# A change to a kernel

A Trainium2 kernel in Tile for eight cores. Each change is traced through the code before it is run; then its result is given, and at the end why.

## The inputs

From the reference program:

~~~python
kernel_name = 'mk_xattn_seq_d1_seqx_r2_ee4a18'
~~~

The reference program's inputs, by name, type and shape, before any split over the cores:

~~~text
x: bfloat16 [32, 512, 512]
ctx_1024: bfloat16 [32, 77, 512]
L0_xattn_norm_w: bfloat16 [512]
L0_xattn_Wq: bfloat16 [512, 512]
L0_xattn_Wkv: bfloat16 [1024, 512]
L0_xattn_Wo: bfloat16 [512, 512]
~~~

## The kernel

This version passes the check below.

~~~python
import numpy as np
import concourse.bass as bass
import concourse.tile as tile
from concourse import mybir
from concourse.libnrt import (
    PhysicalAddress,
    get_dma_mask_from_physical,
    logical_to_physical_core_id,
)
BF = mybir.dt.bfloat16
F32 = mybir.dt.float32
ALU = mybir.AluOpType
ACT = mybir.ActivationFunctionType
ET = mybir.EngineType
NB = 4
T = 512
D = 512
S = 77
H = 16
HD = 32
G = 4
SCALE = 1.0 / float(np.sqrt(HD))
EPS = 1e-6
def input_shard_spec():
    return {}
def _tables():
    half = HD // 2
    inv = 1.0 / 10000.0 ** (np.arange(half, dtype=np.float64) / half)
    freq = np.concatenate([inv, inv])
    fr = np.tile(freq, 4)
    c = np.arange(T)
    t = 4 * (c % 128) + c // 128
    ang = fr[:, None] * t[None, :]
    kk = np.arange(S)
    angk = fr[:, None] * kk[None, :]
    R = np.zeros((HD, HD))
    for d in range(half):
        R[d, d + half] = -1.0
        R[d + half, d] = 1.0
    Rb = np.kron(np.eye(4), R)
    cols = [
        np.eye(128),
        Rb.T,
        Rb,
        np.ones((128, 32)),
        np.cos(angk),
        np.sin(angk),
        np.cos(ang),
        np.sin(ang),
    ]
    return np.concatenate(cols, axis=1).astype(np.float32)
def kernel(tc: tile.TileContext, ins: dict, outs: list) -> None:
    nc = tc.nc
    x, ctx = ins["x"], ins["ctx_1024"]
    nw, wq, wkv, wo = (ins["L0_xattn_" + n] for n in ("norm_w", "Wq", "Wkv", "Wo"))
    out = outs[0]
    import ml_dtypes
    tab_np = _tables().astype(ml_dtypes.bfloat16)
    tab_d = nc.inline_tensor(tab_np, name="rope_tables")
    NT = tab_np.shape[1]
    pid = nc.sync.partition_id()
    from contextlib import ExitStack
    with ExitStack() as st:
        const = st.enter_context(tc.sbuf_pool(name="const", bufs=1))
        work = st.enter_context(tc.sbuf_pool(name="work", bufs=2))
        ps_s = st.enter_context(tc.psum_pool(name="ps_s", bufs=1))
        ps = st.enter_context(tc.psum_pool(name="ps", bufs=1))
        recv = const.tile([128, 7, NB, 4 * D], BF, name="recv")
        NK = 416 + 2 * S
        tab = const.tile([128, NK], BF, name="tab")
        tabq = const.tile([128, 2 * T], BF, name="tabq")
        ident = tab[:, 0:128]
        RbT = tab[:, 128:256]
        ones = tab[:, 384:416]
        cosk = tab[:, 416 : 416 + S]
        sink = tab[:, 416 + S : 416 + 2 * S]
        cosq = tabq[:, 0:T]
        sinq = tabq[:, T : 2 * T]
        x_sb = const.tile([128, NB, 4, D], BF, name="x_sb")
        ctx_sb = work.tile([S, NB, D], BF, name="ctx_sb", bufs=1)
        nw_sb = const.tile([128, 4], BF, name="nw_sb")
        nwf = const.tile([128, 4], F32, name="nwf")
        ss = const.tile([128, NB, 4], F32, name="ss")
        rr = const.tile([128, NB, 4], F32, name="rr")
        warm = const.tile([128, T], BF, name="warm")
        mhalf = const.tile([128, 4], F32, name="mhalf")
        ctxT = [const.tile([128, 4, S], BF, name=f"ctxT{i}") for i in range(NB)]
        K1 = [const.tile([128, G, S], BF, name=f"K1_{i}") for i in range(NB)]
        K2 = [const.tile([128, G, S], BF, name=f"K2_{i}") for i in range(NB)]
        V = [const.tile([S, D], BF, name=f"V{b}") for b in range(NB)]
        wT = {n: const.tile([128, 4, D], BF, name="w" + n) for n in "kqvo"}
        raw = {}
        wsrc = {"k": wkv[0:D, :], "q": wq, "v": wkv[D : 2 * D, :], "o": wo}
        def load_w(eng, nm):
            raw[nm] = work.tile([128, 4, D], BF, name="raw", bufs=2)
            eng.dma_start(out=raw[nm][:], in_=wsrc[nm].rearrange("(n p) d -> p n d", p=128))
        def load_x(b, th=None):
            js = slice(0, 4) if th is None else slice(2 * th, 2 * th + 2)
            nc.sync.dma_start(
                out=x_sb[:, b, js, :],
                in_=x[bass.ds(pid * NB + b, 1)].rearrange("o (p j) d -> p (o j) d", j=4)[:, js, :],
            )
        nc.scalar.dma_start(out=tab[:], in_=tab_d[:, 0:NK])
        load_w(nc.scalar, "k")
        with nc.allow_non_contiguous_dma(reason="512 norm weights"):
            nc.scalar.dma_start(out=nw_sb[:], in_=nw.rearrange("(k p) -> p k", p=128))
        nc.sync.dma_start(
            out=ctx_sb[:],
            in_=ctx[bass.ds(pid * NB, NB)].rearrange("b s d -> s b d"),
        )
        load_x(0, 0)
        load_w(nc.sync, "q")
        nc.sync.dma_start(out=tabq[:], in_=tab_d[:, NK : NK + 2 * T])
        load_x(0, 1)
        va, ac = nc.vector, nc.scalar
        rot = ["m0", "m1", "m2", "m3"]
        cnt = [0]
        lim = [4]
        def bank(shape, dt):
            t = ps.tile(shape, dt, name=rot[cnt[0] % lim[0]])
            cnt[0] += 1
            return t
        def copy(eng, o_, i_):
            if eng is nc.scalar:
                eng.copy(out=o_, in_=i_)
            else:
                eng.tensor_copy(out=o_, in_=i_)
        def w_trans(nm, k, eng):
            pt = bank([128, D], BF)
            for n in range(4):
                nc.tensor.transpose(pt[:, n * 128 : (n + 1) * 128], raw[nm][:, n, k * 128 : (k + 1) * 128], ident)
            if nm == "q":
                if eng is nc.scalar:
                    nc.scalar.activation(out=wT[nm][:, k, :], in_=pt[:], func=ACT.Copy, scale=nwf[:, k : k + 1])
                else:
                    nc.vector.tensor_scalar(out=wT[nm][:, k, :], in0=pt[:], scalar1=nwf[:, k : k + 1], scalar2=None, op0=ALU.mult)
            else:
                copy(eng, wT[nm][:, k, :], pt[:])
        def ctx_trans(b, eng):
            pt = bank([128, 4, 128], BF)
            for k in range(4):
                nc.tensor.transpose(pt[:, k, 0:S], ctx_sb[:, b, k * 128 : (k + 1) * 128], ident[0:S, 0:S])
            copy(eng, ctxT[b][:], pt[:, :, 0:S])
        KB, RB = {}, {}
        def key_mm(b, eng):
            pk = bank([128, G, S], F32)
            for g in range(G):
                for k in range(4):
                    nc.tensor.matmul(pk[:, g, :], lhsT=wT["k"][:, k, g * 128 : (g + 1) * 128], rhs=ctxT[b][:, k, :], start=k == 0, stop=k == 3)
            KB[b] = work.tile([128, G, S], BF, name="kb")
            copy(eng, KB[b][:], pk[:])
        def key_rot(b, eng):
            pr = bank([128, G, S], F32)
            nc.tensor.matmul(pr[:], lhsT=RbT, rhs=KB[b][:], start=True, stop=True)
            RB[b] = work.tile([128, G, S], BF, name="rb")
            copy(eng, RB[b][:], pr[:])
        def key_rope(b, e):
            kb, rb = KB[b], RB[b]
            ta = work.tile([128, G, S], BF, name="kta")
            tb = work.tile([128, G, S], BF, name="ktb")
            cb, sb = (t.unsqueeze(1).to_broadcast([128, G, S]) for t in (cosk, sink))
            mul, add, sub = ALU.mult, ALU.add, ALU.subtract
            e.tensor_tensor(out=K1[b][:], in0=kb[:], in1=cb, op=mul)
            e.tensor_tensor(out=K2[b][:], in0=kb[:], in1=sb, op=mul)
            e.tensor_tensor(out=ta[:], in0=rb[:], in1=sb, op=mul)
            e.tensor_tensor(out=tb[:], in0=rb[:], in1=cb, op=mul)
            e.tensor_tensor(out=K1[b][:], in0=K1[b][:], in1=ta[:], op=add)
            e.tensor_tensor(out=K2[b][:], in0=K2[b][:], in1=tb[:], op=sub)
        def values(b, eng):
            pv = bank([S, D], F32)
            for k in range(4):
                nc.tensor.matmul(pv[:], lhsT=ctxT[b][:, k, :], rhs=wT["v"][:, k, :], start=k == 0, stop=k == 3)
            copy(eng, V[b][:], pv[:])
        def square(b, j, eng):
            if eng is nc.scalar:
                junk = work.tile([128, D], BF, name="junkA", bufs=1)
                eng.activation(out=junk[:], in_=x_sb[:, b, j, :], func=ACT.Square, accum_out=ss[:, b, j : j + 1])
            elif eng is nc.gpsimd:
                junk = work.tile([128, D], F32, name="junkP", bufs=1)
                eng.tensor_tensor(out=junk[:], in0=x_sb[:, b, j, :], in1=x_sb[:, b, j, :], op=ALU.mult)
                eng.tensor_reduce(out=ss[:, b, j : j + 1], in_=junk[:], axis=mybir.AxisListType.X, op=ALU.add)
            else:
                junk = work.tile([128, D], BF, name="junkV", bufs=1)
                eng.scalar_tensor_tensor(out=junk[:], in0=x_sb[:, b, j, :], scalar=1.0, in1=x_sb[:, b, j, :], op0=ALU.mult, op1=ALU.mult, accum_out=ss[:, b, j : j + 1])
        def rstat(b, th):
            js = slice(2 * th, 2 * th + 2)
            nc.gpsimd.tensor_scalar(out=rr[:, b, js], in0=ss[:, b, js], scalar1=1.0 / D, scalar2=EPS, op0=ALU.mult, op1=ALU.add)
            nc.gpsimd.tensor_tensor(out=rr[:, b, js], in0=rr[:, b, js], in1=mhalf[:, 0:2], op=ALU.pow)
        xT, oT, y, AB, PP, RD = {}, {}, {}, {}, {}, {}
        HT = T // 2
        XN = {}
        def x_norm(hb, jj):
            b, th = divmod(hb, 2)
            j = 2 * th + jj
            XN[hb, jj] = work.tile([128, D], BF, name="xn")
            nc.vector.tensor_scalar(out=XN[hb, jj][:], in0=x_sb[:, b, j, :], scalar1=rr[:, b, j : j + 1], scalar2=None, op0=ALU.mult)
        def x_trans(hb, jj, eng):
            b, th = divmod(hb, 2)
            j = 2 * th + jj
            if jj == 0:
                xT[hb] = work.tile([128, 4, HT], BF, name="xT")
            xn = XN.pop((hb, jj))
            pt = bank([128, 4, 128], BF)
            for k in range(4):
                nc.tensor.transpose(pt[:, k, :], xn[:, k * 128 : (k + 1) * 128], ident)
            copy(eng, xT[hb][:, :, jj * 128 : (jj + 1) * 128], pt[:])
        def q_proj(u):
            hb, gp = divmod(u, 2)
            th = hb % 2
            pq = bank([128, 2, HT], F32)
            for gg in range(2):
                g = 2 * gp + gg
                for k in range(4):
                    nc.tensor.matmul(pq[:, gg, :], lhsT=wT["q"][:, k, g * 128 : (g + 1) * 128], rhs=xT[hb][:, k, :], start=k == 0, stop=k == 3)
            A = work.tile([128, 2, HT], BF, name="A")
            B = work.tile([128, 2, HT], BF, name="B")
            for t_, tb in ((A, cosq), (B, sinq)):
                w = tb[:, th * HT : (th + 1) * HT].unsqueeze(1).to_broadcast([128, 2, HT])
                nc.vector.tensor_tensor(out=t_[:], in0=pq[:], in1=w, op=ALU.mult)
            AB[u] = (A, B)
        def scores(u):
            hb, gp = divmod(u, 2)
            b = hb // 2
            sc = ps_s.tile([S, 4, 2, HT], F32, name="sc")
            for gg in range(2):
                for Kx, Q, first in ((K1, AB[u][0], True), (K2, AB[u][1], False)):
                    for h in range(4):
                        r = slice(32 * h, 32 * h + 32)
                        nc.tensor.matmul(sc[:, h, gg, :], lhsT=Kx[b][r, 2 * gp + gg, :], rhs=Q[r, gg, :], start=first, stop=not first)
            P = work.tile([S, 4, 2, HT], BF, name="P")
            nc.scalar.activation(out=P[:], in_=sc[:], func=ACT.Exp, scale=SCALE)
            PP[u] = P
        def dennum(u):
            hb, gp = divmod(u, 2)
            b = hb // 2
            P = PP.pop(u)
            den = ps.tile([128, 2, HT], F32, name="m2")
            num = ps.tile([128, 2, HT], F32, name="m3")
            for h in range(4):
                r = slice(32 * h, 32 * h + 32)
                nc.tensor.matmul(den[r], lhsT=ones[0:S, :], rhs=P[:, h], start=True, stop=True, tile_position=(0, 32 * h))
            for gg in range(2):
                for h in range(4):
                    r = slice(32 * h, 32 * h + 32)
                    c0 = (2 * gp + gg) * 128 + 32 * h
                    nc.tensor.matmul(num[r, gg, :], lhsT=V[b][:, c0 : c0 + 32], rhs=P[:, h, gg, :], start=True, stop=True, tile_position=(0, 32 * h))
            nc.scalar.activation(out=den[:], in_=den[:], func=ACT.Ln)
            rden = work.tile([128, 2, HT], BF, name="rden")
            nc.scalar.activation(out=rden[:], in_=den[:], func=ACT.Exp, scale=-1.0)
            RD[u] = (num, rden)
        def o_mult(u):
            hb, gp = divmod(u, 2)
            if gp == 0:
                oT[hb] = work.tile([128, G, HT], BF, name="oT")
            num, rden = RD.pop(u)
            nc.vector.tensor_tensor(out=oT[hb][:, 2 * gp : 2 * gp + 2, :], in0=num[:], in1=rden[:], op=ALU.mult)
        PO = {}
        def w_mm(hb, jj, gs):
            if gs[0] == 0:
                PO[hb, jj] = bank([128, D], F32)
            for g in gs:
                nc.tensor.matmul(PO[hb, jj][:], lhsT=oT[hb][:, g, jj * 128 : (jj + 1) * 128], rhs=wT["o"][:, g, :], start=g == 0, stop=g == 3)
        def w_add(hb, jj):
            b, th = divmod(hb, 2)
            if jj == 0:
                y[hb] = work.tile([128, 2, D], BF, name="y")
            nc.vector.tensor_tensor(out=y[hb][:, jj, :], in0=PO.pop((hb, jj))[:], in1=x_sb[:, b, 2 * th + jj, :], op=ALU.add)
        def ship(cc, hb):
            b, th = divmod(hb, 2)
            f = slice(th * 2 * D, (th + 1) * 2 * D)
            sem = cc.sems[hb]
            def dst_rows(bb):
                return out[bb].rearrange("(p j) d -> p j d", j=4)[:, 2 * th : 2 * th + 2, :]
            for arm in tc.SwitchCoreId([ET.Pool, ET.SP], n=128):
                rank = arm.logical % 8
                base = arm.logical - rank
                if rank:
                    dst = logical_to_physical_core_id(base, arm.node_id_4)
                    pa = PhysicalAddress.from_phys(dst, node_id=arm.node_id_4)
                    cc.remote_dma(
                        recv[:, rank - 1, b, f],
                        y[hb][:].rearrange("p j d -> p (j d)"),
                        remote_sem=sem,
                        pid=pa.pnc,
                        routing_id=pa.rid,
                        dma_engine_mask=get_dma_mask_from_physical(int(arm), dst),
                    )
                else:
                    if hb == 0:
                        cc.wait_entry_barrier(synchronizes=[recv[:]])
                    nc.sync.dma_start(out=dst_rows(b), in_=y[hb][:])
                    inc = 0
                    for r in range(1, 8):
                        src = logical_to_physical_core_id(base + r, arm.node_id_4)
                        inc += bin(get_dma_mask_from_physical(src, int(arm))).count("1")
                    cc.wait_inc(sem, inc, acquire=[recv[:, :, b, f]])
                    for r in range(1, 8):
                        nc.sync.dma_start(
                            out=dst_rows(r * NB + b),
                            in_=recv[:, r - 1, b, f].rearrange("p (j d) -> p j d", j=2),
                        )
        def heat(n):
            for _ in range(n):
                nc.tensor.matmul(hot[:], lhsT=warm[:, 0:128], rhs=warm[:], start=True, stop=True)
        sqe = nc.scalar
        NH = 2 * NB
        NU = 2 * NH
        with tc.collective(replica_groups=[list(range(8))], shared_outs=[recv[:]], sems=NH) as cc, \
                tc.manual_schedule(engines={ET.PE, ET.Activation, ET.DVE, ET.Pool}):
            nc.vector.memset(warm[:], 0.0)
            nc.gpsimd.memset(mhalf[:], -0.5)
            nc.scalar.preload_act_table_set("natural_log_exp_and_others")
            hot = ps_s.tile([128, T], F32, name="sc")
            heat(9)
            for k in range(4):
                w_trans("k", k, (va, ac)[k % 2])
            ctx_trans(0, ac)
            load_w(nc.sync, "v")
            heat(2)
            key_mm(0, ac)
            square(0, 0, va)
            square(0, 1, ac)
            rstat(0, 0)
            key_rot(0, ac)
            nc.vector.tensor_copy(out=nwf[:], in_=nw_sb[:])
            heat(2)
            for k in range(4):
                w_trans("q", k, (va, ac)[k % 2])
            x_norm(0, 0)
            x_norm(0, 1)
            x_trans(0, 0, ac)
            x_trans(0, 1, va)
            load_x(1)
            load_w(nc.sync, "o")
            for b in range(2, NB):
                load_x(b)
            heat(1)
            key_rope(0, va)
            q_proj(0)
            square(0, 2, ac)
            square(0, 3, ac)
            rstat(0, 1)
            x_norm(1, 0)
            heat(3)
            lim[0] = 2
            for s in range(NU + 3):
                if 2 <= s < NU + 2:
                    o_mult(s - 2)
                if s < NU:
                    scores(s)
                if s + 2 < NU:
                    x_trans(*divmod(s + 2, 2), va)
                if s == 0:
                    for k in range(4):
                        w_trans("v", k, va)
                if s + 1 < NU:
                    q_proj(s + 1)
                if s == 0:
                    values(0, va)
                if 1 <= s <= NU:
                    dennum(s - 1)
                if s == 2:
                    for k in range(4):
                        w_trans("o", k, (va, ac)[k % 2])
                w = s - 3
                if 0 <= w < NU:
                    hb, jj = divmod(w, 2)
                    w_mm(hb, jj, range(G))
                    w_add(hb, jj)
                if s % 4 == 1 and s < 12:
                    b = s // 4 + 1
                    ctx_trans(b, va)
                    key_mm(b, va)
                if s % 4 == 2 and s < 12:
                    b = s // 4 + 1
                    key_rot(b, va)
                    key_rope(b, nc.gpsimd)
                if s % 4 == 3 and s < 12:
                    values(s // 4 + 1, va)
                if s + 3 < NU:
                    x_norm(*divmod(s + 3, 2))
                for i in range(4, 16):
                    if s == max(i - 5 if i % 2 == 0 else i - 5, 0):
                        square(*divmod(i, 4), sqe)
                        if i % 2:
                            rstat(i // 4, i % 4 // 2)
                if 0 <= w < NU and w % 2:
                    ship(cc, w // 2)
~~~

## The check

Each version is built for the chip and then run in the instruction-level simulator with its race detector on. The run must end, and the outputs must be finite and agree with the reference within bounds. A version can fail by a data race, a semaphore race, a deadlock, NaN or inf, wrong values, a read of memory that it has not written, or a refusal by the build. The simulator fills memory that was never written with NaN and refuses most reads of bytes that still belong to an earlier tile. Tile gives a tile its slot at its first write; tiles of one tag take their slots in the order in which the code first writes them, while other ready work may be reordered; a deadlock over slots is found when the kernel is built.

## Change 1, to the kernel above

~~~diff
--- before.py
+++ after.py
@@ -255,22 +255,23 @@
             num, rden = RD.pop(u)
             nc.vector.tensor_tensor(out=oT[hb][:, 2 * gp : 2 * gp + 2, :], in0=num[:], in1=rden[:], op=ALU.mult)
         PO = {}
-        def w_mm(hb, jj, gs):
-            if gs[0] == 0:
-                PO[hb, jj] = bank([128, D], F32)
+        def w_mm(hb, jj, gs, new=True):
+            if gs[0] == 0 and new:
+                PO[hb, jj] = bank([128, D], F32)[:]
             for g in gs:
-                nc.tensor.matmul(PO[hb, jj][:], lhsT=oT[hb][:, g, jj * 128 : (jj + 1) * 128], rhs=wT["o"][:, g, :], start=g == 0, stop=g == 3)
+                nc.tensor.matmul(PO[hb, jj], lhsT=oT[hb][:, g, jj * 128 : (jj + 1) * 128], rhs=wT["o"][:, g, :], start=g == 0, stop=g == 3)
         def w_add(hb, jj):
             b, th = divmod(hb, 2)
             if jj == 0:
                 y[hb] = work.tile([128, 2, D], BF, name="y")
-            nc.vector.tensor_tensor(out=y[hb][:, jj, :], in0=PO.pop((hb, jj))[:], in1=x_sb[:, b, 2 * th + jj, :], op=ALU.add)
-        def ship(cc, hb):
+            nc.vector.tensor_tensor(out=y[hb][:, jj, :], in0=PO.pop((hb, jj)), in1=x_sb[:, b, 2 * th + jj, :], op=ALU.add)
+        def ship(cc, hb, jj, nj, slot):
             b, th = divmod(hb, 2)
-            f = slice(th * 2 * D, (th + 1) * 2 * D)
-            sem = cc.sems[hb]
+            j0 = 2 * th + jj
+            f = slice(j0 * D, (j0 + nj) * D)
+            sems = cc.sems[2 * slot : 2 * slot + 2]
             def dst_rows(bb):
-                return out[bb].rearrange("(p j) d -> p j d", j=4)[:, 2 * th : 2 * th + 2, :]
+                return out[bb].rearrange("(p j) d -> p j d", j=4)[:, j0 : j0 + nj, :]
             for arm in tc.SwitchCoreId([ET.Pool, ET.SP], n=128):
                 rank = arm.logical % 8
                 base = arm.logical - rank
@@ -279,8 +280,8 @@
                     pa = PhysicalAddress.from_phys(dst, node_id=arm.node_id_4)
                     cc.remote_dma(
                         recv[:, rank - 1, b, f],
-                        y[hb][:].rearrange("p j d -> p (j d)"),
-                        remote_sem=sem,
+                        y[hb][:, jj : jj + nj].rearrange("p j d -> p (j d)"),
+                        remote_sem=sems[rank // 4],
                         pid=pa.pnc,
                         routing_id=pa.rid,
                         dma_engine_mask=get_dma_mask_from_physical(int(arm), dst),
@@ -288,24 +289,26 @@
                 else:
                     if hb == 0:
                         cc.wait_entry_barrier(synchronizes=[recv[:]])
-                    nc.sync.dma_start(out=dst_rows(b), in_=y[hb][:])
-                    inc = 0
-                    for r in range(1, 8):
-                        src = logical_to_physical_core_id(base + r, arm.node_id_4)
-                        inc += bin(get_dma_mask_from_physical(src, int(arm))).count("1")
-                    cc.wait_inc(sem, inc, acquire=[recv[:, :, b, f]])
-                    for r in range(1, 8):
-                        nc.sync.dma_start(
-                            out=dst_rows(r * NB + b),
-                            in_=recv[:, r - 1, b, f].rearrange("p (j d) -> p j d", j=2),
-                        )
+                    nc.sync.dma_start(out=dst_rows(b), in_=y[hb][:, jj : jj + nj])
+                    for half in range(2):
+                        rs = range(max(4 * half, 1), 4 * half + 4)
+                        inc = 0
+                        for r in rs:
+                            src = logical_to_physical_core_id(base + r, arm.node_id_4)
+                            inc += bin(get_dma_mask_from_physical(src, int(arm))).count("1")
+                        cc.wait_inc(sems[half], inc, acquire=[recv[:, rs[0] - 1 : rs[-1], b, f]])
+                        for r in rs:
+                            nc.sync.dma_start(
+                                out=dst_rows(r * NB + b),
+                                in_=recv[:, r - 1, b, f].rearrange("p (j d) -> p j d", j=nj),
+                            )
         def heat(n):
             for _ in range(n):
                 nc.tensor.matmul(hot[:], lhsT=warm[:, 0:128], rhs=warm[:], start=True, stop=True)
         sqe = nc.scalar
         NH = 2 * NB
         NU = 2 * NH
-        with tc.collective(replica_groups=[list(range(8))], shared_outs=[recv[:]], sems=NH) as cc, \
+        with tc.collective(replica_groups=[list(range(8))], shared_outs=[recv[:]], sems=2 * (NH + 1)) as cc, \
                 tc.manual_schedule(engines={ET.PE, ET.Activation, ET.DVE, ET.Pool}):
             nc.vector.memset(warm[:], 0.0)
             nc.gpsimd.memset(mhalf[:], -0.5)
@@ -341,15 +344,15 @@
             square(0, 3, ac)
             rstat(0, 1)
             x_norm(1, 0)
+            x_norm(1, 1)
+            x_trans(1, 0, va)
             heat(3)
             lim[0] = 2
-            for s in range(NU + 3):
+            for s in range(NU + 2):
                 if 2 <= s < NU + 2:
                     o_mult(s - 2)
                 if s < NU:
                     scores(s)
-                if s + 2 < NU:
-                    x_trans(*divmod(s + 2, 2), va)
                 if s == 0:
                     for k in range(4):
                         w_trans("v", k, va)
@@ -359,14 +362,18 @@
                     values(0, va)
                 if 1 <= s <= NU:
                     dennum(s - 1)
+                if s + 3 < NU:
+                    x_trans(*divmod(s + 3, 2), va)
                 if s == 2:
                     for k in range(4):
                         w_trans("o", k, (va, ac)[k % 2])
                 w = s - 3
-                if 0 <= w < NU:
+                if 0 <= w < NU - 2:
                     hb, jj = divmod(w, 2)
                     w_mm(hb, jj, range(G))
                     w_add(hb, jj)
+                    if jj:
+                        ship(cc, hb, 0, 2, hb)
                 if s % 4 == 1 and s < 12:
                     b = s // 4 + 1
                     ctx_trans(b, va)
@@ -374,15 +381,24 @@
                 if s % 4 == 2 and s < 12:
                     b = s // 4 + 1
                     key_rot(b, va)
-                    key_rope(b, nc.gpsimd)
                 if s % 4 == 3 and s < 12:
                     values(s // 4 + 1, va)
-                if s + 3 < NU:
-                    x_norm(*divmod(s + 3, 2))
                 for i in range(4, 16):
-                    if s == max(i - 5 if i % 2 == 0 else i - 5, 0):
+                    if s == max(i - 6, 0):
                         square(*divmod(i, 4), sqe)
                         if i % 2:
                             rstat(i // 4, i % 4 // 2)
-                if 0 <= w < NU and w % 2:
-                    ship(cc, w // 2)
+                if s % 4 == 2 and s < 12:
+                    key_rope(s // 4 + 1, nc.gpsimd)
+                if s + 4 < NU:
+                    x_norm(*divmod(s + 4, 2))
+                if s == NU:
+                    fin = ps_s.tile([128, 2, D], F32, name="sc")
+                    for jj in range(2):
+                        PO[NH - 1, jj] = fin[:, jj, :]
+                        w_mm(NH - 1, jj, range(2), False)
+                if s == NU + 1:
+                    for jj in range(2):
+                        w_mm(NH - 1, jj, range(2, G))
+                        w_add(NH - 1, jj)
+                        ship(cc, NH - 1, jj, 1, NH - 1 + jj)
~~~

### Trace

1. Hunks in order.
- `w_mm`/`w_add`: `PO` now holds an AP (`bank(...)[:]`), and a `new` flag skips the allocation. Touches tags m0/m1.
- `ship`: takes `jj, nj, slot`; a two-semaphore slice `cc.sems[2 * slot : 2 * slot + 2]`; `f` and `dst_rows` of `nj` rows; sender picks `sems[rank // 4]`.
- Rank 0 arm: two waits, each over part of `recv`.
- Collective: `sems=2 * (NH + 1)` = 18.
- Prologue: adds `x_norm(1, 1)` and `x_trans(1, 0, va)` (tags xn, xT, one bank).
- Loop: `NU + 2` = 18 trips; `x_trans` index s+3, placed after `dennum`; `w` limited to below 14; `ship` directly after `w_add`.
- Squares at `max(i - 6, 0)`; `key_rope` after them; `x_norm` index s+4.
- Tail: `fin` on tag "sc" of ps_s; split `w_mm`; two one-row ships.

2. `PO` types. In-loop: `PO[hb, jj] = bank([128, D], F32)[:]`, then the matmul takes `PO[hb, jj]` and `w_add` takes `PO.pop((hb, jj))`. Both uses lost their `[:]` together. Tail: `fin[:, jj, :]` is [128, 512], the same shape. Legal on PE (PSUM write) and on DVE (one PSUM input, one SBUF input).

3. Semaphore indices. Slots 0..6 come from `ship(cc, hb, 0, 2, hb)` with hb 0..6. The tail gives `NH - 1 + jj` = 7 and 8. Slot 8 takes `sems[16:18]`, the last two of 18. No slot is used twice, so no semaphore has two uses.
Question: do sender and waiter agree? `rank // 4` is 0 for ranks 1..3 and 1 for 4..7. Receiver: half 0 gives `range(1, 4)`, half 1 `range(4, 8)`. `inc` sums mask bits over exactly those ranks, and one wait meets each full total. A different sender group cannot fill the count.

4. Acquired regions. `recv[:, rs[0] - 1 : rs[-1], b, f]`: half 0 is 0:3, half 1 is 3:7. Later reads use `recv[:, r - 1, ...]`, r-1 in 0..2 and 3..6. Every read lies inside the region acquired just before it. For nj=2, hb=0: j0=0, f=0:1024. hb=1: j0=2, f=1024:2048. Tail hb=7: b=3, th=1, j0=2 then 3, f=1024:1536 then 1536:2048. `y[hb][:, jj : jj + nj]` flattens to 512 columns, matching f; the rearrange with `j=nj` gives [128, 1, 512], as does `dst_rows`. No region of `recv` is written twice, so nothing is overwritten before it is read. The entry wait remains under `hb == 0`, met once, since hb=0 ships once.

5. `xn` slots (bufs=2). First writes go in index order 0,1,2,3, then s+4. Index 2 takes the slot of index 0, whose reader `x_trans(0, 0)` precedes it. Index 3 replaces index 1, read by `x_trans(0, 1)`. In the loop, index s+4 replaces s+2: at s=0, index 2, transposed before the loop; at s=5, index 7, transposed at s=4; at s=11, index 13, transposed at s=10. Every release comes from earlier code.

6. `xT` slots (bufs=2). `x_trans` at jj=0 first writes `xT[hb]` at s=2hb-3. The replaced `xT[hb-2]` is last read by `q_proj(2hb-3)`, issued at s=2hb-4. For hb=2: written at s=1, after `q_proj(1)` at s=0. For hb=7: written at s=11, after `q_proj(11)` at s=10. Consumers: `q_proj(2hb)` is at s=2hb-1 and needs index 2hb+1, transposed at s=2hb-2. For hb=1, index 3 is transposed at s=0 and `q_proj(2)` is at s=1. The last index, 15, is at s=12, before `q_proj(14)` at s=13. No read precedes its write.

7. Statistics. `x_norm(n)` reads `rr` of token group n, written by the `rstat` at the odd partner. At step s, squares through i=s+6 are already in the code, while n=s+4 needs at most s+5. At s=0, squares 4,5,6 and `rstat(1, 0)` precede `x_norm(2, 0)`. At s=1, square 7 and `rstat(1, 1)` come, so n=5 is covered by the earlier `rstat`. At s=2, n=6 uses `rstat(1, 1)`. At s=9, i=15 ends the list; n=15 is normalized at s=11. In the prologue `x_norm(1, 1)` follows `rstat(0, 1)`. The `x_sb` loads for b=1..3 are all issued before the loop, so an earlier square only waits longer.

8. Moved `key_rope`. It runs on Pool with SBUF operands only, at s=2, 6, 10, after `key_rot` in the same trip. `K1[b]`, `K2[b]` are first read by `scores(4b)` at s=4, 8, 12. KB and RB have two slots: `key_mm(2)` at s=5 replaces KB[0], read by the prologue's `key_rope(0, va)`; `key_mm(3)` at s=9 replaces KB[1], read at s=2. This holds.

9. PSUM rotation. The extra prologue bank shifts the phase of `cnt`, but each m0/m1 tile has its reader written directly after its matmuls, before another `bank` call. Moving `x_trans` behind `dennum` keeps that. m2/m3: `dennum(s - 1)` follows `o_mult(s - 2)`, which reads the earlier num. Two slots therefore never wait on later code.

10. `fin`. The sc slot is S×4×2×256 fp32 = 8192 bytes per partition, four banks; m0..m3 fill the other four. `fin` is 2×512×4 = 4096 bytes, so the slot does not grow. At s=16 no `scores` runs; the former tile's last reader, Exp of u=15, is at s=15. The first matmul on `fin` can wait for that release without a cycle.

11. Split accumulation. At s=16, `o_mult(14)` writes `oT[7]` g=0,1; then `w_mm(7, jj, range(2), False)` issues g=0 with start, and g=1. At s=17, `o_mult(15)` writes g=2,3, followed by g=2 and g=3 with stop.
Question: does the second start erase the first partial sum? The Trainium skill's PSUM page says a first matmul clears the written bits over its 2 KiB bank in the written quadrants. `fin[:, 0, :]` is exactly 2048 bytes, one bank, and `fin[:, 1, :]` is the next. The groups are in different banks, so both survive. M=128 writes all partitions read by `w_add`.
PE finishing jj=1 while DVE reads jj=0 also concerns different banks.

12. Tail coverage. w reaches 13 at s=16, so hb 0..6 ship at s=4,6,...,16, and hb=7 at s=17. All output rows are covered. `y[7]` reuses the slot of `y[5]`, shipped at s=14. `ship(7, 0)` reads only row 0 while `w_add(7, 1)` writes row 1; neither crosses. oT[7], first written at s=16, replaces oT[5], last read for w=11 at s=14.

13. Waits and deadlock. Pool meets `ship` before its `rstat` in an even trip. The ship needs `w_add` on DVE, whose predecessors use `rr` from earlier trips only. Rank 0's waits depend on senders that never wait on rank 0's copies in the printed lines. With all dependencies pointing backward in code, no cycle appears. The internals of `tc.collective` are not printed; 18 semaphores are below the 256 on the core, of which some are reserved.

14. Weighing. No fault was followed to a failure. The riskiest new access is the two open groups in `fin`; it closes on `PO[NH - 1, jj] = fin[:, jj, :]`, one full bank each. The second is the split wait, closed by `sems[rank // 4]` against `rs`. The forecast is a pass, with residual doubt over unseen collective internals.

Verdict before the run: it passes the check (chance of passing: 88 in 100).

### Result

The version passed the check.

## Why change 1 passed

A near version read memory that it had not written, or went out of bounds:

~~~text
concourse.bass_interp.WorkerFailure: Worker process crashed during simulation: 1 (exit code 1), 2 (exit code 1), 3 (exit code 1), 4 (exit code 1), 5 (exit code 1), 6 (exit code 1), 7 (exit code 1), 8 (exit code 1)
Worker 1 raised RuntimeError: Attempt to read data for sbuf tensor rr_116 (id: 14) accessed memory that's uninitialized
(The other workers' errors are in this exception's `raised`, and on stderr.)
~~~

From that version to this one:

~~~diff
--- before.py
+++ after.py
@@ -382,9 +382,6 @@
                     b = s // 4 + 1
                     key_rot(b, va)
-                    key_rope(b, nc.gpsimd)
                 if s % 4 == 3 and s < 12:
                     values(s // 4 + 1, va)
-                if s + 4 < NU:
-                    x_norm(*divmod(s + 4, 2))
                 for i in range(4, 16):
                     if s == max(i - 6, 0):
@@ -392,4 +389,8 @@
                         if i % 2:
                             rstat(i // 4, i % 4 // 2)
+                if s % 4 == 2 and s < 12:
+                    key_rope(s // 4 + 1, nc.gpsimd)
+                if s + 4 < NU:
+                    x_norm(*divmod(s + 4, 2))
                 if s == NU:
                     fin = ps_s.tile([128, 2, D], F32, name="sc")
~~~

The likeliest break was `x_norm` reading `rr` ahead of the `rstat` that fills it. At s=0 the loop normalizes index 4, `divmod(4, 2)` = (2, 0), so it reads `rr[:, 1, 0:1]`. That value comes only from `rstat(1, 0)`, issued at i=5. With `if s == max(i - 6, 0):`, the values i=4, 5 and 6 all fall in trip 0.

In this version `if s + 4 < NU:` stands after the square loop, so the write precedes the read in the code. In the near version `x_norm` stood before that loop, and the read at s=0 came first. Tile derives its order from earlier accesses in the code, so nothing made the read wait for a later `rstat`. All eight workers crashed, and Worker 1 reports "Attempt to read data for sbuf tensor rr_116" that is uninitialized.

Only trip 0 was exposed: from s=1 on, the `rstat` needed for index s+4 stands in an earlier trip (index 5 uses trip 0's, index 6 uses trip 1's). The same hunks move `key_rope` too; it touches no `rr`, so the message points to the `x_norm` lines. The deciding rule, that the first read must follow the first write, comes from the code order and the message.

On a chip. No chip run of this version is shown, and a pass in the simulator leaves that open.

The trace in hindsight. The forecast was right. Step 7 decided it: "At s=0, squares 4,5,6 and `rstat(1, 0)` precede `x_norm(2, 0)`", exactly the order that the near version lacked. Step 14 ranked the `fin` groups as riskier, though that access held as step 11 said.

Step 13 is false in "Pool meets `ship` before its `rstat` in an even trip". In the loop `rstat` falls at s=0, 1, 3, 5, 7 and 9, while `ship` falls at even trips 4 to 16 and at 17, so no trip has both. Its no-cycle finding stands, and the pass settles it for the simulator. Step 13 also rested on the unprinted internals of `tc.collective`; the pass settles the 18 semaphores and split waits in the simulator.

To carry over. When a software pipeline is moved one trip earlier, check the first trip, where clamped indices such as `max(i - 6, 0)` put producer and consumer in the same trip: the producer must then stand first in the code.
